# A change to a kernel

A Trainium2 kernel in raw Bass. Each change is traced through the code before it is run; then its result is given, and at the end why.

## The inputs

From the reference program:

~~~python
kernel_name = 'mk_gnn_preln_d1_gnn_r8_6732b0'
~~~

The reference program's inputs, by name, type and shape:

~~~text
x: float32 [12500, 256]
src: int32 [212500]
dst: int32 [212500]
edge_attr_128: float32 [212500, 128]
node_vec1: float32 [12500, 1]
node_vec1_n2: float32 [12500, 1]
L0_gnn_z_in: float32 [512, 256]
L0_gnn_z_out: float32 [512, 256]
L0_gnn_W_cent: float32 [1, 256]
L0_gnn_b_cent: float32 [256]
L0_gnn_W_vor: float32 [1, 256]
L0_gnn_b_vor: float32 [256]
L0_gnn_W_sum: float32 [128, 256]
L0_gnn_b_sum: float32 [256]
~~~

## The kernel

This version passes the check below. Parts that the changes do not touch are left out, as marked.

~~~python
from contextlib import ExitStack
import concourse.bass as bass
from concourse import mybir
ALU = mybir.AluOpType
ACT = mybir.ActivationFunctionType
F32 = mybir.dt.float32
BF16 = mybir.dt.bfloat16
F16 = mybir.dt.float16
I32 = mybir.dt.int32
P = 128
TABLES = 0
QUAD = 4
LOAD_TILES = 5
EDGE_SLOTS = 6
NODE_P = 125
# ... lines 16 to 22 left out
ROW_GROUP = 4
PAIR_ROWS = P * ROW_GROUP
PAIR_SLOTS = 4
STAGE = 2
TABLE_SLOTS = 3
LATE_SLOTS = 14
INDEX_RING = 8
HOT_RING = 3
LOAD_AHEAD = 4
# ... lines 32 to 40 stand in the diff
    E, F = edge.shape
    DEG = z_in.shape[0]
    KZ = DEG // P
    FULL = E // P
    REST = E - FULL * P
    NT = FULL + (REST > 0)
    NQ = -(-NT // QUAD)
    NW = N // NODE_P
    SW = SORT_WINDOWS
    HALVES = NW // SW
    LOC = HALVES * NODE_P
    ROW = F + 1
    NTP = NQ * QUAD
    NLOAD = FULL // LOAD_TILES
    assert N == NW * NODE_P and NODE_P <= P and NW <= P and F == P and NW == HALVES * SW and HALVES == 2 and LOC <= 256
    assert NT % QUAD == 1 and REST > 0 and FULL % LOAD_TILES == 0 and DEG % P == 0
    assert NW % X_WINDOWS == 0 and DEG <= 2048 and sum(SEGMENT_QUADS) == NQ and SW * QUAD <= 512
# ... lines 58 to 68 left out
    sums = nc.dram_tensor("sums", (P, piece0[NS], LOC), F32).ap()
    def tiles(q):
        return range(min(QUAD, NT - q * QUAD))
    def scattered(slot, n):
        return sum(1 for c in range(min(n, FULL)) if c // LOAD_TILES % EDGE_SLOTS == slot)
    key_chunks = [(0, 0, HEAD), (0, HEAD, NTP // 2), (0, NTP // 2, NT), (1, 0, NTP // 2), (1, NTP // 2, NT)]
# ... lines 75 to 94 stand in the diff
    for i in range(SRC_KEYS, KEYS):
        put(quad0[1] + i - SRC_KEYS, ("keys", i, 0))
    for s in range(1, NS):
        put(quad0[s] - 4, ("starts", s, 0))
# ... lines 99 to 104 stand in the diff
            put(q, todo["totals"].pop(0)[1])
        left = [x for x in todo["piece"] if x[0] < s]
        if q >= quad0[s] + LAG and left:
            for _ in range(min(-(-len(left) // max(1, quad0[s + 1] - 4 - q)), len(left))):
                put(q, todo["piece"].pop(0)[1])
        if q >= STATS0 and todo["stats"]:
            put(q, todo["stats"].pop(0)[1])
        while q >= KEYS1 and todo["main"]:
            kind, i = todo["main"][0][1][0], todo["main"][0][0]
            if kind == "z" and todo["stats"]:
# ... lines 115 to 121 stand in the diff
                break
    assert not todo["totals"] and not todo["stats"]
    after = [x[1] for x in todo["piece"]] + [x[1] for x in todo["main"]]
    early = [(s, w) for s in range(2) for w in range(SW)]
    late = [(s, w) for w in range(SW) for s in range(2, NS)]
    tables_in = early + late
    store_start = list(range(0, SW, STORE_WINDOWS)) + [SW]
    with ExitStack() as ctx:
        def sb(name, shape, dt=F32):
            return ctx.enter_context(nc.sbuf_tensor(name, shape, dt))
        def sem(name):
            return ctx.enter_context(nc.semaphore(name))
        base = sb("base", [P, NW, D])
        work = base[:, :, :].rearrange("p a b -> p (a b)")
        src_i = work[:, 0:NT].bitcast(I32)
        dst_i = work[:, NTP:NTP + NT].bitcast(I32)
        edge_ring = sb("edge_ring", [P, EDGE_SLOTS, LOAD_TILES, ROW])
        late_ring = edge_ring[:, :, :, :].rearrange("p a b f -> p (a b f)")[:, 0:LATE_SLOTS * LOC].rearrange(
            "p (a n) -> p a n", n=LOC)
        edge_last = sb("edge_last", [P, ROW])
        key_f = sb("key_f", [P, NTP])
# ... lines 143 to 160 stand in the diff
        ident_h = sb("ident_h", [P, P], F16)
        before_b = sb("before_b", [P, P], BF16)
        after_b = sb("after_b", [P, P], BF16)
        unmark_b = sb("unmark_b", [P, P], BF16)
        ones_b = sb("ones_b", [P, P], BF16)
        ones_f = sb("ones_f", [P, P])
        mark_col = sb("mark_col", [P, 1])
        iota_n = sb("iota_n", [P, LOC])
# ... lines 169 to 178 left out
        lists = sb("lists", [P, 5, SW])
# ... lines 180 to 187 left out
        piece_ring = sb("piece_ring", [P, PAIR_SLOTS, ROW_GROUP, ROW])
        hot_n = sb("hot_n", [P, 2, ROW_GROUP, LOC])
        carry = sb("carry", [P, 2, P])
        stage = sb("stage", [P, 2, STAGE, LOC])
        table_ring = sb("table_ring", [P, TABLE_SLOTS, LOC])
        bins = sb("bins", [P, KZ])
        vec_cols = sb("vec_cols", [P, 2, NW])
        rows_b = sb("rows_b", [P, 5, D])
        w_sb = sb("w_sb", [P, D])
        stats = sb("stats", [P, 2, 6])
# ... lines 198 to 204 stand in the diff
        bank = [ctx.enter_context(nc.psum_tensor(f"bank{i}", [P, 512], F32)) for i in range(8)]
        ps_rank = bank[0][:, 0:SW * QUAD]
# ... lines 207 to 212 stand in the diff
        s_src_in = sem("s_src_in")
        s_dst_in = sem("s_dst_in")
        s_const_in = sem("s_const_in")
        s_z_in = sem("s_z_in")
        s_fill_out = sem("s_fill_out")
        s_edge = [sem(f"s_edge{i}") for i in range(EDGE_SLOTS)]
        s_edge_last = sem("s_edge_last")
        s_x = [sem(f"s_x{i}") for i in range(NW // X_WINDOWS)]
# ... lines 221 to 224 left out
        s_table_in = [sem(f"s_table_in{i}") for i in range(TABLE_SLOTS)]
        s_late_in = [sem(f"s_late_in{i}") for i in range(LATE_SLOTS)]
# ... lines 227 to 243 left out
        s_pos = sem("s_pos")
# ... lines 245 to 247 left out
        s_hot_n = sem("s_hot_n")
        s_piece = sem("s_piece")
        s_carry = sem("s_carry")
        s_staged = sem("s_staged")
        s_hot = sem("s_hot")
        s_count = sem("s_count")
        s_mean = sem("s_mean")
# ... lines 255 to 261 stand in the diff
        s_pre = sem("s_pre")
        s_norm = sem("s_norm")
        s_gate = sem("s_gate")
        s_node = sem("s_node")
        s_y = sem("s_y")
        s_added = sem("s_added")
        def by_partition(ap):
            return ap.rearrange("(p w) d -> p w d", w=NW)
        def wait_scattered(eng, n):
            for slot in range(EDGE_SLOTS):
                if scattered(slot, n):
                    eng.wait_ge(s_scatter[slot], 16 * scattered(slot, n))
            if n > FULL:
                eng.wait_ge(s_scatter_last, 16)
        def wait_sums(eng, n):
            stores = -(-n // STAGE)
            for b in range(2):
                if (stores + 1 - b) // 2:
                    eng.wait_ge(s_sum_out[b], 16 * ((stores + 1 - b) // 2))
        def table_at(j):
            if j < NE:
                return table_ring[:, j % TABLE_SLOTS, :], s_table_in[j % TABLE_SLOTS], 16 * (j // TABLE_SLOTS + 1)
            slot, turn = (j - NE) % LATE_SLOTS, (j - NE) // LATE_SLOTS
            return late_ring[:, slot, :], s_late_in[slot], 16 * (turn + 1)
        def load_table(eng, j):
            s, w = tables_in[j]
# ... lines 288 to 304 stand in the diff
            sp.dma_start(src_i[:, 0:FULL], src[0:FULL * P].rearrange("(p t) -> p t", p=P)).then_inc(s_src_in, 16)
            def load_edges(g):
                if g >= EDGE_SLOTS:
                    sp.wait_ge(s_scatter[g % EDGE_SLOTS], 16 * LOAD_TILES * (g // EDGE_SLOTS))
                sp.dma_start(edge_ring[:, g % EDGE_SLOTS, :, 0:F],
# ... lines 310 to 312 left out
            sp.dma_start(dst_i[:, 0:FULL], dst[0:FULL * P].rearrange("(p t) -> p t", p=P)).then_inc(s_dst_in, 16)
            for g in range(1, EDGE_SLOTS):
                load_edges(g)
            sp.wait_ge(s_cleared, 1)
            sp.dma_start(edge_last[0:REST, 0:F], edge[FULL * P:E, :]).then_inc(s_edge_last, 16)
            for s in range(NS):
                sp.dma_start(area[s][edges_in[s]:edges_in[s] + PAIR_ROWS, :].rearrange("(p k) f -> p (k f)", p=P),
                             fill).then_inc(s_fill_out, 16)
            for k, v in enumerate((cent, vor)):
                sp.dma_start(vec_cols[0:NODE_P, k, :], v.rearrange("(p w) o -> p (w o)", w=NW)).then_inc(s_const_in, 16)
            for k, v in enumerate((w_cent, w_vor, b_cent, b_vor, b_sum)):
                row = v if k < 2 else v.rearrange("(o d) -> o d", o=1)
                sp.dma_start(rows_b[:, k, :], row[0].partition_broadcast(P)).then_inc(s_const_in, 16)
            sp.dma_start(w_sb[:, :], w_sum).then_inc(s_const_in, 16)
# ... lines 327 to 333 stand in the diff
                for p0, p1 in ((0, WIDE_P), (WIDE_P, NODE_P)):
                    sp.dma_start(base[p0:p1, w0:w1, :], by_partition(x)[p0:p1, w0:w1, :]).then_inc(s_x[i], 16)
            def load_piece(s, c):
                n = piece0[s] + c
                if c == 0:
                    sp.wait_ge(s_fill_out, 16 * NS)
                    wait_scattered(sp, min(quad0[s + 1] * QUAD, NT))
                    sp.wait_ge(s_lists, s + 1)
                if n >= PAIR_SLOTS:
                    sp.wait_ge(s_piece, n - PAIR_SLOTS + 1)
                row = sp.value_load(row_i[32 * (s % 2):32 * (s % 2) + 1, c:c + 1], min_val=0, max_val=edges_in[s])
                sp.dma_start(piece_ring[:, n % PAIR_SLOTS, :, :].rearrange("p k f -> p (k f)"),
                             area[s][bass.ds(row, PAIR_ROWS), :].rearrange("(p k) f -> p (k f)", k=ROW_GROUP)
                             ).then_inc(s_piece_in[n % PAIR_SLOTS], 16)
            X0 = quad0[1] + 4
            for q in range(NQ):
# ... lines 350 to 352 left out
                if X0 <= q < X0 + 2 * len(s_x) and (q - X0) % 2 == 0:
                    if q == X0:
                        sp.wait_ge(s_keys, KEYS)
                    x_windows((q - X0) // 2)
                for what, s, i in side[q] + (after if q == NQ - 1 else []):
                    if what == "z":
# ... lines 359 to 370 stand in the diff
            sp.wait_ge(s_out, 16 * 4 * (len(store_start) - 1))
        @block.gpsimd
        def _(pool):
            g = nc.gpsimd
            g.iota(pid[:, :], pattern=[[0, 1]], base=0, channel_multiplier=1,
                   allow_small_or_imprecise_dtypes=True).then_inc(s_made, 1)
            g.iota(iota_n[:, :], pattern=[[1, LOC]], base=0, channel_multiplier=0,
                   allow_small_or_imprecise_dtypes=True).then_inc(s_made, 1)
            g.iota(iota_w[:, :, :, :], pattern=[[1, SW], [0, 2 * QUAD]], base=0, channel_multiplier=0,
                   allow_small_or_imprecise_dtypes=True).then_inc(s_made, 1)
            g.iota(iota_c[:, :], pattern=[[1, CMAX]], base=0, channel_multiplier=0,
                   allow_small_or_imprecise_dtypes=True).then_inc(s_made, 1)
            g.iota(iota_loc[:, :, :, :], pattern=[[1, LOC], [0, 2 * QUAD]], base=0, channel_multiplier=0,
                   allow_small_or_imprecise_dtypes=True).then_inc(s_made, 1)
            g.iota(bins[:, :], pattern=[[P, KZ]], base=0, channel_multiplier=1,
                   allow_small_or_imprecise_dtypes=True).then_inc(s_made, 1)
            for q in range(NQ):
                pool.wait_ge(s_index, q + 1)
                for t in tiles(q):
# ... lines 390 to 392 left out
                    if c < FULL:
                        load, slot, at = c // LOAD_TILES, c // LOAD_TILES % EDGE_SLOTS, c % LOAD_TILES
                        if at == 0:
                            pool.wait_ge(s_row_key, load + 1)
                        g.indirect_dma_start(rows, bass.IndirectOffsetOnAxis(index, 0), edge_ring[:, slot, at, :],
# ... lines 398 to 402 left out
            for j in range(NE, len(tables_in)):
                if tables_in[j][0] < NS - 1:
                    load_table(pool, j)
        @block.vector
        def _(dve):
            v = nc.vector
            chained = [0]
            def mark(ins):
                chained[0] += 1
                ins.then_inc(s_chain, 1)
                return chained[0]
            def need(count):
                dve.wait_ge(s_chain, count)
            def link(ins):
                need(mark(ins))
            link(v.memset(fill, -1.0))
            v.memset(src_i[:, FULL:NT], 0)
            v.memset(dst_i[:, FULL:NT], 0)
            v.memset(edge_last[:, :], 0.0)
            v.memset(halves[:, :, NT:NTP], -1.0)
            v.memset(src_w[:, NT:NTP], -1.0)
            v.memset(key_f[:, NT:NTP], 0.0)
            v.memset(mark_col[:, :], -MARK)
            v.memset(ones_b[:, :], 1.0).then_inc(s_cleared, 1)
            link(v.memset(ones_f[:, :], 1.0))
            dve.wait_ge(s_made, 2)
            v.tensor_scalar(ident[:, :], iota_n[:, 0:P], pid[:, :], None, ALU.is_equal)
            v.tensor_scalar(ident_h[:, :], iota_n[:, 0:P], pid[:, :], None, ALU.is_equal)
            v.tensor_scalar(unmark_b[:, :], iota_n[:, 0:P], pid[:, :], -MARK, ALU.is_equal, ALU.mult)
            v.tensor_scalar(after_b[:, :], iota_n[:, 0:P], pid[:, :], None, ALU.is_le)
            link(v.tensor_scalar(junk[:, :, :].rearrange("p t n -> p (t n)")[:, 0:P], iota_n[:, 0:P], pid[:, :], MARK,
                                 ALU.is_equal, ALU.mult))
# ... lines 435 to 440 stand in the diff
                k, c0, c1 = key_chunks[i]
                whole = (src_i, dst_i)[k][:, c0:c1]
                quot, rest, over = (work[:, (2 + j) * NTP + c0:(2 + j) * NTP + c1] for j in range(3))
                work_i = work[:, 5 * NTP + c0:5 * NTP + c1].bitcast(I32)
                dve.wait_ge((s_src_in, s_dst_in)[k], 32)
                link(v.tensor_scalar(rest, whole, -(NW - 1) / 2, 1.0 / NW, ALU.add, ALU.mult))
                link(v.tensor_copy(work_i, rest))
                link(v.tensor_copy(quot, work_i))
                link(v.scalar_tensor_tensor(out=rest, in0=quot, scalar=-float(NW), in1=whole, op0=ALU.mult, op1=ALU.add))
                link(v.tensor_scalar(over, rest, float(NW), None, ALU.is_ge))
                link(v.tensor_tensor(quot, quot, over, ALU.add))
                link(v.scalar_tensor_tensor(out=rest, in0=over, scalar=-float(NW), in1=rest, op0=ALU.mult, op1=ALU.add))
                link(v.tensor_scalar(over, rest, float(SW), None, ALU.is_ge))
                link(v.scalar_tensor_tensor(out=rest, in0=over, scalar=-float(SW), in1=rest, op0=ALU.mult, op1=ALU.add))
                link(v.scalar_tensor_tensor(out=quot, in0=over, scalar=float(NODE_P), in1=quot, op0=ALU.mult, op1=ALU.add))
                if k == 0:
                    v.scalar_tensor_tensor(out=key_f[:, c0:c1], in0=rest, scalar=256.0, in1=quot,
                                           op0=ALU.mult, op1=ALU.add)
                full = min(c1, FULL) - c0
                for to in (halves[:, 2 + k, :], src_w[:, :])[0:2 - k]:
                    v.tensor_copy(to[:, c0:c0 + full], rest[:, 0:full])
                    if c1 > FULL:
                        v.tensor_scalar(to[:, FULL:NT], rest[:, full:full + 1], valid[:, 0:1], valid[:, 1:2],
                                        ALU.mult, ALU.add)
                v.tensor_copy(halves[:, k, c0:c1], quot).then_inc(s_keys, 1)
                dve.wait_ge(s_keys, i + 1)
            def hot_tiles(to, h):
                return v.tensor_tensor(to, src_w[:, h * QUAD:(h + 1) * QUAD].unsqueeze(1).to_broadcast([P, SW, QUAD]),
                                       iota_w[:, :, 0, :], ALU.is_equal)
            def totals(h):
# ... lines 471 to 473 left out
            def starts(s):
# ... lines 475 to 480 left out
                v.tensor_tensor(start_of[:, s % 2, :], upto[:, 0:SW * QUAD], counts[:, 0:SW * QUAD], ALU.subtract).then_inc(s_starts, 1)
                dve.wait_ge(s_starts, s + 1)
            def make_lists(s):
# ... lines 484 to 487 left out
                many, ends, begins, origin, change = (lists[:, i, :] for i in range(5))
                link(v.scalar_tensor_tensor(out=n_int[:, 0, :], in0=end, scalar=PAIR_ROWS - 1.0, in1=first,
                                            op0=ALU.add, op1=ALU.subtract))
                link(v.tensor_scalar(n_int[:, 1, :], n_int[:, 0, :], -PAIR_ROWS, None, ALU.bitwise_and))
                link(v.tensor_scalar(many, n_int[:, 1, :], 1.0 / PAIR_ROWS, 1.0, ALU.mult, ALU.max))
                link(v.tensor_tensor_scan(ends, ones_f[:, 0:1].to_broadcast([P, SW]), many, 0.0, ALU.mult, ALU.add))
                link(v.tensor_tensor(begins, ends, many, ALU.subtract))
                link(v.scalar_tensor_tensor(out=origin, in0=begins, scalar=-float(PAIR_ROWS), in1=first,
                                            op0=ALU.mult, op1=ALU.add))
                v.tensor_copy(change[:, 0:1], origin[:, 0:1])
                v.tensor_scalar(last_i[:, s, 0:SW - 1], ends[:, 0:SW - 1], piece0[s] - 1.0, None, ALU.add)
                v.memset(last_i[:, s, SW - 1:SW], piece0[s] + C - 1)
                v.tensor_tensor(change[:, 1:SW], origin[:, 1:SW], origin[:, 0:SW - 1], ALU.subtract).then_inc(s_list_row, 1)
                dve.wait_ge(s_list_col, s + 1)
                link(v.tensor_copy(cols[0:SW, :], ps_total[0:SW, 0:2]))
                v.tensor_scalar(step[0:SW, 0:C], iota_c[0:SW, 0:C], cols[0:SW, 0:1], None, ALU.is_ge).then_inc(s_step, 1)
                dve.wait_ge(s_first_row, s + 1)
                link(v.scalar_tensor_tensor(out=row_f[:, 0:C], in0=iota_c[:, 0:C], scalar=float(PAIR_ROWS),
                                            in1=ps_total[:, 0:C], op0=ALU.mult, op1=ALU.add))
                if s >= 2:
                    dve.wait_ge(s_staged, piece0[s - 1])
                at = slice(32 * b, 32 * b + 1)
                v.tensor_scalar(row_i[at, 0:C], row_f[at, 0:C], float(edges_in[s]), None, ALU.min).then_inc(s_first_taken, 1)
                dve.wait_ge(s_window_of, s + 1)
                v.memset(same[:, b, 0:1], 0.0)
                link(v.tensor_scalar(wkey[:, b, 0:C], ps_total[:, 0:C], -1.0, 256.0, ALU.add, ALU.mult))
                v.tensor_tensor(same[:, b, 1:C], wkey[:, b, 1:C], wkey[:, b, 0:C - 1], ALU.is_equal).then_inc(s_lists, 1)
                dve.wait_ge(s_lists, s + 1)
            def piece(s, c):
                n = piece0[s] + c
                if c == 0:
                    dve.wait_ge(s_lists, s + 1)
                dve.wait_ge(s_piece_in[n % PAIR_SLOTS], 16 * (n // PAIR_SLOTS + 1))
# ... lines 521 to 527 stand in the diff
            def hist(h):
                if h >= 2:
                    dve.wait_ge(s_count, h - 1)
                n, c = len(tiles(h)), h * QUAD
                for hot, iota, k, bins_ in ((hot_loc, iota_loc, 0, LOC), (hot_win, iota_w, 2, SW)):
                    last = v.tensor_tensor(hot[:, h % 2, :, :, 0:n],
                                           halves[:, k:k + 2, c:c + n].unsqueeze(1).to_broadcast([P, bins_, 2, n]),
                                           iota[:, :, :, 0:n], ALU.is_equal)
                last.then_inc(s_hot, 1)
            def stat(w):
# ... lines 538 to 540 left out
                    dve.wait_ge(s_mean, w - 1)
                link(v.bn_stats(stats[0:NODE_P, w % 2, :], base[0:NODE_P, w, :]))
                v.bn_aggr(meanvar[0:NODE_P, w, :], stats[0:NODE_P, w % 2, :]).then_inc(s_mean, 1)
                if w == NW - 1:
                    dve.wait_ge(s_mean, NW)
# ... lines 546 to 557 stand in the diff
                dve.wait_ge(s_root, 1)
# ... lines 559 to 567 stand in the diff
                if w >= 2:
# ... lines 569 to 591 stand in the diff
                for part in (gate[0:NODE_P, b, 0:D], gate[0:NODE_P, b, D:2 * D]):
# ... lines 593 to 602 stand in the diff
                v.tensor_tensor(acc, ps_z[b][0:NODE_P, 0:D], acc, ALU.add).then_inc(s_node, 1)
                yield
            def node(w):
                works = ([node_args(w)] if w < NW else []) + ([node_sum(w - 1)] if w > 0 else [])
# ... lines 607 to 613 stand in the diff
                v.tensor_tensor(base[0:NODE_P, w, :], ps_y[n % 2][0:NODE_P, 0:D], base[0:NODE_P, w, :],
                                ALU.add).then_inc(s_added, 1)
            def hot_rows(q):
                if q >= HOT_RING:
                    dve.wait_ge(s_based, q - HOT_RING + 1)
# ... lines 619 to 626 left out
            keys(0)
            dve.wait_ge(s_made, 3)
            for h in range(quad0[1]):
                totals(h)
# ... lines 631 to 633 left out
            for q in range(NQ):
                if q + 1 < NQ:
                    hot_rows(q + 1)
                for what, s, i in side[q] + (after if q == NQ - 1 else []):
                    if what == "keys":
                        keys(s)
                    elif what == "totals":
                        totals(s)
                    elif what == "starts":
                        starts(s)
                    elif what == "lists":
                        make_lists(s)
                    elif what == "hist":
                        hist(s)
                    elif what == "stats":
                        stat(s)
                    elif what == "degrees":
                        degrees()
                    elif what == "node":
                        node(s)
# ... lines 654 to 662 stand in the diff
                if c < pieces[NS - 1]:
                    piece(NS - 1, c)
# ... lines 665 to 671 stand in the diff
            act.wait_ge(s_cleared, 1)
            act.dma_start(src_i[0:REST, FULL:NT], src[FULL * P:E].rearrange("(p t) -> p t", t=1)).then_inc(s_src_in, 16)
            act.dma_start(dst_i[0:REST, FULL:NT], dst[FULL * P:E].rearrange("(p t) -> p t", t=1)).then_inc(s_dst_in, 16)
            def positions(q):
                act.wait_ge(s_rank, q + 1)
# ... lines 677 to 679 left out
                part = ps_rank.rearrange("p (w t) -> p w t", t=QUAD)
                for t in range(QUAD):
                    last = a.activation(junk[:, t, :], part[:, :, t], ACT.Relu, bias=mark_col[:, :],
                                        accum_out=pos_f[:, q % 4, t:t + 1])
                last.then_inc(s_pos, 1)
            def row_keys(g):
                act.wait_ge(s_keys, 1 if (g + 1) * LOAD_TILES <= HEAD else SRC_KEYS)
                act.wait_ge(s_edge[g % EDGE_SLOTS], 16 * (g // EDGE_SLOTS + 1))
                a.activation(edge_ring[:, g % EDGE_SLOTS, :, F], key_f[:, g * LOAD_TILES:(g + 1) * LOAD_TILES],
                             ACT.Copy).then_inc(s_row_key, 1)
            def piece(s, c):
# ... lines 691 to 695 left out
                a.activation(carry[:, n % 2, :], ident[:, :], ACT.Copy,
                             scale=same[:, s % 2, c:c + 1]).then_inc(s_carry, 1)
# ... lines 698 to 701 left out
                a.activation(stage[:, b, n % STAGE, :], ps_piece[n % 2][:, 0:LOC], ACT.Copy).then_inc(s_staged, 1)
# ... lines 703 to 708 left out
            for q in range(NQ):
# ... lines 710 to 713 left out
                if q == NQ - 2:
                    act.wait_ge(s_edge_last, 16)
                    a.activation(edge_last[:, F:ROW], key_f[:, FULL:NT], ACT.Copy).then_inc(s_row_key, 1)
                for what, s, i in side[q] + (after if q == NQ - 1 else []):
                    if what == "degrees":
                        act.wait_ge(s_var, 1)
                        a.activation(rstd[0:NODE_P, 1, :], rstd[0:NODE_P, 0, :], ACT.Sqrt).then_inc(s_root, 1)
# ... lines 721 to 731 stand in the diff
                        piece(s, i)
            ahead = pieces[NS - 1] - SW
            lag = LOAD_LAG
            for c in range(pieces[NS - 1] + lag):
                if c < pieces[NS - 1]:
                    piece(NS - 1, c)
                if c >= ahead + lag:
                    load_table(act, NE + (c - ahead - lag) * LATE + LATE - 1)
        @block.tensor
        def _(pe):
            t_ = nc.tensor
            def totals(h):
# ... lines 744 to 747 left out
                t_.matmul(ps_total[:, 0:SW * QUAD], ones_b[:, :], hot_t[:, h % 2, :, :].rearrange("p w t -> p (w t)"),
                          start=(h == quad0[s]), stop=(h == quad0[s + 1] - 1)).then_inc(s_total, 1)
            def make_lists(s):
                C = pieces[s]
                pe.wait_ge(s_list_row, s + 1)
                t_.matmul(ps_total[0:SW, 0:1], lists[0:1, 2, :], ones_f[0:1, 0:1], start=True, stop=True)
                t_.matmul(ps_total[0:SW, 1:2], lists[0:1, 4, :], ones_f[0:1, 0:1], start=True,
                          stop=True).then_inc(s_list_col, 1)
                pe.wait_ge(s_step, s + 1)
                t_.matmul(ps_total[:, 0:C], cols[0:SW, 1:2].to_broadcast([SW, P]), step[0:SW, 0:C], start=True,
                          stop=True).then_inc(s_first_row, 1)
                pe.wait_ge(s_first_taken, s + 1)
                t_.matmul(ps_total[:, 0:C], ones_f[0:SW, :], step[0:SW, 0:C], start=True,
                          stop=True).then_inc(s_window_of, 1)
            def rank(q):
                s = segment_of(q)
                if q == quad0[s]:
                    pe.wait_ge(s_starts, s + 1)
                    t_.matmul(ps_rank, ident[:, :], start_of[:, s % 2, :], start=True, stop=True)
                pe.wait_ge(s_hot_w, q + 1)
                hot = hot_w[:, q % HOT_RING, :, :].rearrange("p w t -> p (w t)")
                t_.matmul(ps_rank, before_b[:, :], hot, start=False, stop=True,
                          skip_group_check=True).then_inc(s_rank, 1)
            def rebase(q):
                pe.wait_ge(s_pos, q + 1)
                hot = hot_w[:, q % HOT_RING, :, :].rearrange("p w t -> p (w t)")
                t_.matmul(ps_rank, after_b[:, :], hot, start=False, stop=False, skip_group_check=True)
                t_.matmul(ps_rank, unmark_b[:, :], hot, start=False, stop=True, skip_group_check=True).then_inc(s_based, 1)
            def piece(s, c):
# ... lines 777 to 780 left out
                to = ps_piece[n % 2][:, 0:LOC]
                for k in range(ROW_GROUP):
                    last = t_.matmul(to, piece_ring[:, n % PAIR_SLOTS, k, 0:F], hot_n[:, n % 2, k, :], start=(k == 0),
                                     stop=(c == 0 and k == ROW_GROUP - 1))
                if c > 0:
                    pe.wait_ge(s_carry, n + 1)
                    pe.wait_ge(s_staged, n)
                    last = t_.matmul(to, carry[:, n % 2, :], stage[:, (n - 1) // STAGE % 2, (n - 1) % STAGE, :],
                                     start=False, stop=True)
                last.then_inc(s_piece, 1)
            def product(n, i, slots):
                half = i % 2 * NODE_P
                if n >= 2:
                    pe.wait_ge(s_added, n - 1)
                for k, j in enumerate(slots):
                    table, landed, count = table_at(j)
                    pe.wait_ge(landed, count)
                    last = t_.matmul(ps_y[n % 2][0:NODE_P, 0:D], table[:, half:half + NODE_P], w_sb[:, :],
                                     start=(k == 0), stop=(k == len(slots) - 1))
                last.then_inc(s_y, 1)
            def count(h):
                pe.wait_ge(s_hot, h + 1)
                for t in tiles(h):
                    for k, acc in enumerate((ps_out_count, ps_in_count)):
                        c = h * QUAD + t
# ... lines 806 to 829 stand in the diff
            for q in range(NQ):
                rank(q)
                for what, s, i in side[q] + (after if q == NQ - 1 else []):
                    if what == "totals":
                        totals(s)
                    elif what == "lists":
                        make_lists(s)
                    elif what == "hist":
# ... lines 838 to 849 stand in the diff
                            spread_degrees(s + 1)
                        pick_z(s)
# ... lines 852 to 860 stand in the diff
                if c < pieces[NS - 1]:
                    piece(NS - 1, c)
# ... lines 863 to 869 stand in the diff
    import numpy as _np
    import concourse.bacc as _bacc
    from concourse import mybir as _mybir
    from concourse.bass_utils import run_bass_kernel_spmd as _run
    nc = _bacc.Bacc("TRN2", target_bir_lowering=False, num_devices=1)
    arrays, aps = {}, {}
    for name in _INS:
        a = _np.ascontiguousarray(inputs[name])
        arrays[f"in_{name}_dram"] = a
        aps[name] = nc.dram_tensor(f"in_{name}_dram", a.shape, _mybir.dt.from_np(a.dtype), kind="ExternalInput").ap()
    n, d = inputs['x'].shape
    f = inputs['edge_attr_128'].shape[1]
    out = nc.dram_tensor("out_0_dram", (n, d), _mybir.dt.float32, kind="ExternalOutput").ap()
    tables = [nc.dram_tensor(f"table{t}", (n // NODE_P * P, f), _mybir.dt.float32).ap() for t in range(TABLES)]
# ... lines 884 to 888 left out
~~~

## The check

Each version is built for the chip and then run in the instruction-level simulator with its race detector on. The run must end, and the outputs must be finite and agree with the reference within bounds. A version can fail by a data race, a semaphore race, a deadlock, NaN or inf, wrong values, a read of memory that it has not written, or a refusal by the build. The simulator fills memory that was never written with NaN and refuses most reads of bytes that still belong to an earlier tile.

## Change 1, to the kernel above

~~~diff
--- before.py
+++ after.py
@@ -32,9 +32,12 @@
 MARK = 2.0 ** 18
 LOAD_LAG = STAGE + 4
 PRODUCT_LAG = LOAD_LAG + 4
-BUDGET = 4.3
-COST = {"keys": 8.0, "totals": 0.22, "starts": 2.0, "lists": 8.0, "hist": 1.5, "stats": 0.65, "z": 0.0, "degrees": 12.0,
-        "node": 4.6, "piece": 1.5, "table": 0.7}
+BUDGET = 4.9
+BACKLOG = 2.0
+BASE = (0.35, 0.75)
+COST = {"keys": (8.0, 0.0), "totals": (0.2, 0.2), "starts": (2.0, 0.0), "lists": (8.0, 2.0), "hist": (1.35, 1.1),
+        "stats": (0.62, 0.0), "z": (0.0, 0.0), "degrees": (2.0, 1.0), "node": (3.8, 2.9), "piece": (1.15, 1.45),
+        "table": (0.45, 0.55)}
 def gnn_kernel(nc, x, src, dst, edge, cent, vor, z_in, z_out, w_cent, b_cent, w_vor, b_vor, w_sum, b_sum,
                tables, out):
     N, D = x.shape
@@ -75,20 +78,23 @@
     KEYS = len(key_chunks)
     SRC_KEYS = 3
     assert HEAD >= SEGMENT_QUADS[0] * QUAD
+    def window(v):
+        return v // HALVES + v % HALVES * SW
     side = [[] for _ in range(NQ)]
     LAG = INDEX_RING + 2
     todo = {"totals": [(s, ("totals", h, 0)) for s in range(1, NS) for h in range(quad0[s], quad0[s + 1])],
             "piece": [(s, ("piece", s, c)) for s in range(NS - 1) for c in range(pieces[s])],
             "main": ([(0, ("hist", h, 0)) for h in range(NQ)] + [(0, ("z", 0, 0)), (0, ("degrees", 0, 0))]
                      + [(0, ("node", w, 0)) for w in range(NW + 1)]
-                     + [(s, ("table", s, i)) for s in range(2) for i in range(NW)]),
+                     + [(1, ("table", 1, i)) for i in range(NW)]),
             "stats": [(0, ("stats", w, 0)) for w in range(NW)]}
     KEYS1 = quad0[1] + KEYS - SRC_KEYS
     STATS0 = quad0[1] + 50
-    spent = [0.0] * NQ
+    backlog = [0.0, 0.0]
     def put(q, item):
         side[q].append(item)
-        spent[q] += COST[item[0]]
+        for e in range(2):
+            backlog[e] += COST[item[0]][e]
     put(0, ("lists", 0, 0))
     for i in range(1, SRC_KEYS):
         put(i - 1, ("keys", i, 0))
@@ -99,6 +105,8 @@
         put(quad0[s] - 3, ("lists", s, 0))
     for q in range(2, NQ):
         s = segment_of(q)
+        for e in range(2):
+            backlog[e] = max(0.0, backlog[e] + BASE[e] - BUDGET)
         left = [x for x in todo["totals"] if x[0] == s + 1]
         n = -(-len(left) // max(1, quad0[s + 1] - 5 - q)) if s + 1 < NS and q < quad0[s + 1] - 4 else 0
         for _ in range(min(n, len(left))):
@@ -115,7 +123,7 @@
                 break
             if kind == "table" and (any(x[0] <= i for x in todo["piece"]) or q < quad0[i + 1] + LAG):
                 break
-            if spent[q] and spent[q] + COST[kind] > BUDGET:
+            if max(backlog[e] + min(COST[kind][e], BUDGET) for e in range(2)) > BUDGET + BACKLOG:
                 break
             put(q, todo["main"].pop(0)[1])
             if kind in ("z", "degrees"):
@@ -143,18 +151,19 @@
         src_w = sb("src_w", [P, NTP], BF16)
         ZW, NH = 2 * KZ * D, 2 * KZ * NODE_P
         HL, HW = 2 * QUAD * LOC, 2 * QUAD * SW
-        shared = sb("shared", [P, max(NH + 3 * ZW // 2 + ZW, HL + HW + HL // 2 + 2 * NTP)])
+        shared = sb("shared", [P, max(2 * NH + ZW + 6 * D + 2 * NODE_P, HL + HW + HL // 2 + 2 * NTP)])
         def counting(at, n):
             return shared[:, at:at + n].bitcast(BF16)
         hot_loc = counting(0, HL).rearrange("p (b h k t) -> p b h k t", b=2, k=2, t=QUAD)
         hot_win = counting(HL, HW).rearrange("p (b h k t) -> p b h k t", b=2, k=2, t=QUAD)
         iota_loc = counting(HL + HW, HL // 2).rearrange("p (h k t) -> p h k t", k=2, t=QUAD)
         halves = counting(HL + HW + HL // 2, 2 * NTP).rearrange("p (k t) -> p k t", k=4)
-        z_hot = shared[:, 0:NH].bitcast(BF16).rearrange("p (b k i n) -> p b k i n", b=2, i=2, k=KZ)
-        z_parts = shared[:, NH:NH + 3 * ZW // 2].bitcast(BF16).rearrange("p (i n) -> p i n", i=3)
-        z_f = shared[:, NH + 3 * ZW // 2:NH + 3 * ZW // 2 + ZW]
-        gate = z_f[:, 0:4 * D].rearrange("p (b n) -> p b n", b=2)
-        normed = z_f[:, 4 * D:6 * D].rearrange("p (b n) -> p b n", b=2)
+        z_hot = shared[:, 0:2 * NH].rearrange("p (b k n) -> p b k n", b=2, k=KZ)
+        z_sb = shared[:, 2 * NH:2 * NH + ZW]
+        gate = shared[:, 2 * NH + ZW:2 * NH + ZW + 4 * D].rearrange("p (b n) -> p b n", b=2)
+        normed = shared[:, 2 * NH + ZW + 4 * D:2 * NH + ZW + 6 * D].rearrange("p (b n) -> p b n", b=2)
+        deg_all = shared[:, 2 * NH + ZW + 6 * D:2 * NH + ZW + 6 * D + 2 * NODE_P].bitcast(F16).rearrange(
+            "p (b n) -> p b n", b=2)
         hot_w = sb("hot_w", [P, HOT_RING, SW, QUAD], BF16)
         hot_t = sb("hot_t", [P, 2, SW, QUAD], BF16)
         ident = sb("ident", [P, P])
@@ -198,7 +207,7 @@
         meanvar = sb("meanvar", [P, NW, 2])
         rstd = sb("rstd", [P, 3, NW])
         shift = sb("shift", [P, NW])
-        outdeg = sb("outdeg", [P, NW])
+        b_of = sb("b_of", [P, 2, D])
         degc = sb("degc", [P, 2, LOC], F16)
         out_count = sb("out_count", [P, LOC])
         fill = piece_ring[:, 0, :, :].rearrange("p k f -> p (k f)")
@@ -207,6 +216,7 @@
         ps_total = bank[1]
         ps_piece = bank[2:4]
         ps_out_count, ps_in_count = bank[4][0:SW, 0:LOC], bank[5][0:SW, 0:LOC]
+        iota_ps = bank[0][:, 256:256 + LOC]
         ps_deg = [bank[6], bank[4]]
         ps_z = [bank[7], bank[5]]
         ps_y = bank[6:8]
@@ -255,7 +265,8 @@
         s_var = sem("s_var")
         s_root = sem("s_root")
         s_deg = sem("s_deg")
-        s_turned = sem("s_turned")
+        s_deg_all = sem("s_deg_all")
+        s_b_of = sem("s_b_of")
         s_degrow = sem("s_degrow")
         s_zhot = sem("s_zhot")
         s_z = sem("s_z")
@@ -288,17 +299,18 @@
             to, landed, _ = table_at(j)
             if j < NE:
                 if j >= TABLE_SLOTS:
-                    eng.wait_ge(s_y, y_of[j - TABLE_SLOTS])
+                    eng.wait_ge(*used[j - TABLE_SLOTS])
             elif j < NE + LATE_SLOTS:
                 wait_scattered(eng, NT)
             else:
-                eng.wait_ge(s_y, y_of[j - LATE_SLOTS])
+                eng.wait_ge(*used[j - LATE_SLOTS])
             wait_sums(eng, piece0[s] + edges_in[s] // PAIR_ROWS + w + 1)
             at = eng.value_load(last_i[0:1, s, w:w + 1], min_val=0, max_val=piece0[NS] - 1)
             eng.dma_start(to, sums[:, bass.ds(at, 1), :].rearrange("p o f -> p (o f)")).then_inc(landed, 16)
         NE = len(early)
         LATE = NS - 2
-        y_of = [2 * j + 2 for j in range(NE)] + [2 * NE + 2 * ((j - NE) // LATE) + 2 for j in range(NE, len(tables_in))]
+        used = ([(s_z, 2 * w + 2) for w in range(SW)] + [(s_y, 2 * w + 2) for w in range(SW)]
+                + [(s_y, NW + 2 * w + 2) for w in range(SW) for _ in range(LATE)])
         block = ctx.enter_context(nc.Block())
         @block.sync
         def _(sp):
@@ -327,7 +339,7 @@
             def z_tables():
                 sp.wait_ge(s_count, NQ)
                 for k, z in enumerate((z_in, z_out)):
-                    sp.dma_start(z_f[:, k * KZ * D:(k + 1) * KZ * D].rearrange("p (c d) -> p c d", c=KZ),
+                    sp.dma_start(z_sb[:, k * KZ * D:(k + 1) * KZ * D].rearrange("p (c d) -> p c d", c=KZ),
                                  z.rearrange("(c p) d -> p c d", p=P)).then_inc(s_z_in, 16)
             def x_windows(i):
                 w0, w1 = i * X_WINDOWS, (i + 1) * X_WINDOWS
@@ -359,12 +371,14 @@
                         z_tables()
                     elif what == "piece":
                         load_piece(s, i)
+                    elif what == "node" and s < NW and s % 2 == 0:
+                        load_table(sp, s // 2)
                     elif what == "table" and i % 2 == 0:
                         load_table(sp, s * SW + i // 2)
             for c in range(pieces[NS - 1]):
                 load_piece(NS - 1, c)
             for w0, w1 in zip(store_start, store_start[1:]):
-                sp.wait_ge(s_added, 2 * NE + 2 * w1)
+                sp.wait_ge(s_added, NW + 2 * w1)
                 for a, b in ((w0, w1), (SW + w0, SW + w1)):
                     for p0, p1 in ((0, WIDE_P), (WIDE_P, NODE_P)):
                         sp.dma_start(by_partition(out)[p0:p1, a:b, :], base[p0:p1, a:b, :]).then_inc(s_out, 16)
@@ -435,6 +449,7 @@
             v.scalar_tensor_tensor(out=before_b[:, :], in0=iota_n[:, 0:P], scalar=pid[:, :],
                                    in1=junk[:, :, :].rearrange("p t n -> p (t n)")[:, 0:P],
                                    op0=ALU.is_gt, op1=ALU.add)
+            v.tensor_copy(iota_ps, iota_n[:, :])
             link(v.tensor_scalar(valid[:, 0:1], pid[:, :], float(REST), None, ALU.is_lt))
             link(v.tensor_scalar(valid[:, 1:2], valid[:, 0:1], -1.0, None, ALU.add))
             def keys(i):
@@ -521,7 +536,7 @@
                 if n >= 2:
                     dve.wait_ge(s_piece, n - 1)
                 v.scalar_tensor_tensor(out=hot_n[:, n % 2, :, :],
-                                       in0=iota_n[:, :].unsqueeze(1).to_broadcast([P, ROW_GROUP, LOC]),
+                                       in0=iota_ps.unsqueeze(1).to_broadcast([P, ROW_GROUP, LOC]),
                                        scalar=wkey[:, s % 2, c:c + 1],
                                        in1=piece_ring[:, n % PAIR_SLOTS, :, F:ROW].to_broadcast([P, ROW_GROUP, LOC]),
                                        op0=ALU.add, op1=ALU.is_equal).then_inc(s_hot_n, 1)
@@ -546,12 +561,6 @@
                     v.tensor_scalar(rstd[0:NODE_P, 0, :], meanvar[0:NODE_P, :, 1], EPS, None, ALU.add).then_inc(s_var, 1)
             def degrees():
                 dve.wait_ge(s_count, NQ)
-                dve.wait_ge(s_z_in, 32)
-                link(v.tensor_copy(z_parts[:, 0, :], z_f))
-                link(v.tensor_tensor(z_f, z_f, z_parts[:, 0, :], ALU.subtract))
-                link(v.tensor_copy(z_parts[:, 1, :], z_f))
-                link(v.tensor_tensor(z_f, z_f, z_parts[:, 1, :], ALU.subtract))
-                link(v.tensor_copy(z_parts[:, 2, :], z_f))
                 v.tensor_copy(out_count[0:SW, :], ps_out_count)
                 v.tensor_scalar(degc[0:SW, 0, :], ps_in_count, DEG - 1.0, None, ALU.min)
                 v.tensor_scalar(degc[0:SW, 1, :], ps_out_count, DEG - 1.0, None, ALU.min).then_inc(s_deg, 1)
@@ -559,9 +568,7 @@
                 link(v.reciprocal(rstd[0:NODE_P, 2, :], rstd[0:NODE_P, 1, :]))
                 v.scalar_tensor_tensor(out=shift[0:NODE_P, :], in0=meanvar[0:NODE_P, :, 0], scalar=-1.0,
                                        in1=rstd[0:NODE_P, 2, :], op0=ALU.mult, op1=ALU.mult).then_inc(s_deg, 1)
-                dve.wait_ge(s_turned, 1)
-                v.tensor_copy(outdeg[0:NODE_P, :], bank[7][0:NODE_P, 0:NW]).then_inc(s_deg, 1)
-                dve.wait_ge(s_deg, 3)
+                dve.wait_ge(s_deg, 2)
                 dve.wait_ge(s_const_in, 16 * 8)
             def node_args(w):
                 b = w % 2
@@ -569,23 +576,24 @@
                     dve.wait_ge(s_node, w - 1)
                 for k in range(2):
                     last = v.scalar_tensor_tensor(out=gate[0:NODE_P, b, k * D:(k + 1) * D], in0=rows_b[0:NODE_P, k, :],
-                                                  scalar=vec_cols[0:NODE_P, k, w:w + 1], in1=rows_b[0:NODE_P, 2 + k, :],
+                                                  scalar=vec_cols[0:NODE_P, k, window(w):window(w) + 1], in1=rows_b[0:NODE_P, 2 + k, :],
                                                   op0=ALU.mult, op1=ALU.add)
                     if k == 0:
                         yield
                 last.then_inc(s_pre, 1)
                 yield
-                dve.wait_ge(s_degrow, w + 1)
+                dve.wait_ge(s_deg_all, w + 1)
                 if w >= 2:
                     dve.wait_ge(s_z, w - 1)
-                deg = ps_deg[b][:, 0:2 * NODE_P].unsqueeze(1)
-                v.tensor_tensor(z_hot[:, b, :, :, :].rearrange("p k i n -> p k (i n)"),
-                                deg.to_broadcast([P, KZ, 2 * NODE_P]),
-                                bins[:, :].unsqueeze(2).to_broadcast([P, KZ, 2 * NODE_P]), ALU.is_equal).then_inc(s_zhot, 1)
+                for i in range(KZ):
+                    last = v.tensor_scalar(z_hot[:, b, i, :], deg_all[:, b, :], bins[:, i:i + 1], None, ALU.is_equal)
+                    if i % 2 == 1 and i + 1 < KZ:
+                        yield
+                last.then_inc(s_zhot, 1)
                 yield
             def node_sum(w):
                 b = w % 2
-                acc = base[0:NODE_P, w, :]
+                acc = base[0:NODE_P, window(w), :]
                 dve.wait_ge(s_norm, w + 1)
                 m = mark(v.tensor_tensor(acc, acc, normed[0:NODE_P, b, :], ALU.add))
                 dve.wait_ge(s_gate, w + 1)
@@ -593,10 +601,6 @@
                     yield
                     need(m)
                     m = mark(v.tensor_tensor(acc, acc, part, ALU.add))
-                yield
-                need(m)
-                m = mark(v.scalar_tensor_tensor(out=acc, in0=rows_b[0:NODE_P, 4, :], scalar=outdeg[0:NODE_P, w:w + 1],
-                                                in1=acc, op0=ALU.mult, op1=ALU.add))
                 yield
                 need(m)
                 dve.wait_ge(s_z, w + 1)
@@ -607,7 +611,7 @@
                 while works:
                     works = [x for x in works if next(x, "done") != "done"]
             def add_product(n, i, before):
-                w = i // 2 + i % 2 * SW
+                w = window(i)
                 dve.wait_ge(s_y, n + 1)
                 if before:
                     dve.wait_ge(s_added, before)
@@ -654,9 +658,9 @@
                     elif what == "piece":
                         piece(s, i)
                     elif what == "table":
-                        if s == 0 and i == 0:
+                        if i == 0:
                             dve.wait_ge(s_node, NW)
-                        add_product(s * NW + i, i, i + 1 if s else 0)
+                        add_product(i, i, 0)
                 index(q)
             ahead = pieces[NS - 1] - SW
             for c in range(pieces[NS - 1] + PRODUCT_LAG):
@@ -665,7 +669,7 @@
                 if c >= ahead + PRODUCT_LAG:
                     w = c - ahead - PRODUCT_LAG
                     for i in (2 * w, 2 * w + 1):
-                        add_product(2 * NE + i, i, NW + i + 1)
+                        add_product(NW + i, i, i + 1)
         @block.scalar
         def _(act):
             a = nc.scalar
@@ -721,11 +725,19 @@
                     elif what == "node" and s < NW:
                         b = s % 2
                         if s == 0:
-                            act.wait_ge(s_deg, 3)
+                            act.wait_ge(s_deg, 2)
                         if s >= 2:
                             act.wait_ge(s_node, s - 1)
-                        a.activation(normed[0:NODE_P, b, :], base[0:NODE_P, s, :], ACT.Relu, bias=shift[0:NODE_P, s:s + 1],
-                                     scale=rstd[0:NODE_P, 2, s:s + 1]).then_inc(s_norm, 1)
+                        w = window(s)
+                        act.wait_ge(s_degrow, s + 1)
+                        a.activation(deg_all[:, b, :], ps_deg[b][:, 0:2 * NODE_P], ACT.Copy).then_inc(s_deg_all, 1)
+                        if s % 2 == 0:
+                            if s >= 4:
+                                act.wait_ge(s_z, s - 2)
+                            a.activation(b_of[0:SW, s // 2 % 2, :], rows_b[0:SW, 4, :], ACT.Copy,
+                                         scale=ident[0:SW, s // 2:s // 2 + 1]).then_inc(s_b_of, 1)
+                        a.activation(normed[0:NODE_P, b, :], base[0:NODE_P, w, :], ACT.Relu, bias=shift[0:NODE_P, w:w + 1],
+                                     scale=rstd[0:NODE_P, 2, w:w + 1]).then_inc(s_norm, 1)
                         act.wait_ge(s_pre, s + 1)
                         a.activation(gate[0:NODE_P, b, :], gate[0:NODE_P, b, :], ACT.Sigmoid).then_inc(s_gate, 1)
                     elif what == "piece":
@@ -806,24 +818,31 @@
                         last = t_.matmul(acc, hot_win[:, h % 2, :, k, t], hot_loc[:, h % 2, :, k, t],
                                          start=(c == 0), stop=(c == NT - 1))
                 last.then_inc(s_count, 1)
-            def spread_degrees(w):
-                if w >= 2:
-                    pe.wait_ge(s_zhot, w - 1)
-                half = w // SW * NODE_P
-                t_.matmul(ps_deg[w % 2][:, 0:2 * NODE_P], ident_h[0:SW, w % SW:w % SW + 1].to_broadcast([SW, P]),
+            def spread_degrees(v):
+                w, half = v // 2, v % 2 * NODE_P
+                if v >= 2:
+                    pe.wait_ge(s_deg_all, v - 1)
+                t_.matmul(ps_deg[v % 2][:, 0:2 * NODE_P], ident_h[0:SW, w:w + 1].to_broadcast([SW, P]),
                           degc[0:SW, :, half:half + NODE_P], start=True, stop=True).then_inc(s_degrow, 1)
-            def pick_z(w):
-                pe.wait_ge(s_zhot, w + 1)
-                if w >= 2:
-                    pe.wait_ge(s_node, w - 1)
-                b, n = w % 2, 0
+            def pick_z(v):
+                w, half = v // 2, v % 2 * NODE_P
+                to = ps_z[v % 2][0:NODE_P, 0:D]
+                if v == 0:
+                    pe.wait_ge(s_z_in, 32)
+                    pe.wait_ge(s_const_in, 16 * 8)
+                if v >= 2:
+                    pe.wait_ge(s_node, v - 1)
+                table, landed, count = table_at(w)
+                pe.wait_ge(landed, count)
+                t_.matmul(to, table[:, half:half + NODE_P], w_sb[:, :], start=True, stop=False)
+                pe.wait_ge(s_b_of, w + 1)
+                t_.matmul(to, out_count[0:SW, half:half + NODE_P], b_of[0:SW, w % 2, :], start=False, stop=False)
+                pe.wait_ge(s_zhot, v + 1)
                 for k in range(2):
                     for c in range(KZ):
-                        for part in range(3):
-                            at = (k * KZ + c) * D
-                            last = t_.matmul(ps_z[b][0:NODE_P, 0:D], z_hot[:, b, c, k, :], z_parts[:, part, at:at + D],
-                                             start=(n == 0), stop=(n == 6 * KZ - 1))
-                            n += 1
+                        at = (k * KZ + c) * D
+                        last = t_.matmul(to, z_hot[:, v % 2, c, k * NODE_P:(k + 1) * NODE_P], z_sb[:, at:at + D],
+                                         start=False, stop=(k == 1 and c == KZ - 1))
                 last.then_inc(s_z, 1)
             for h in range(quad0[1]):
                 totals(h)
@@ -838,12 +857,6 @@
                         count(s)
                     elif what == "degrees":
                         pe.wait_ge(s_deg, 1)
-                        for half in range(HALVES):
-                            last = t_.matmul(bank[7][0:NODE_P, half * SW:(half + 1) * SW],
-                                             out_count[0:SW, half * NODE_P:(half + 1) * NODE_P], ident[0:SW, 0:SW],
-                                             start=True, stop=True)
-                        last.then_inc(s_turned, 1)
-                        pe.wait_ge(s_deg, 3)
                         spread_degrees(0)
                     elif what == "node" and s < NW:
                         if s + 1 < NW:
@@ -852,9 +865,9 @@
                     elif what == "piece":
                         piece(s, i)
                     elif what == "table":
-                        if s == 0 and i == 0:
+                        if i == 0:
                             pe.wait_ge(s_node, NW)
-                        product(s * NW + i, i, [s * SW + i // 2])
+                        product(i, i, [s * SW + i // 2])
                 rebase(q)
             ahead = pieces[NS - 1] - SW
             for c in range(pieces[NS - 1] + PRODUCT_LAG):
@@ -863,7 +876,7 @@
                 if c >= ahead + PRODUCT_LAG:
                     w = c - ahead - PRODUCT_LAG
                     for i in (2 * w, 2 * w + 1):
-                        product(2 * NE + i, i, range(NE + w * LATE, NE + (w + 1) * LATE))
+                        product(NW + i, i, range(NE + w * LATE, NE + (w + 1) * LATE))
 _INS = ['x', 'src', 'dst', 'edge_attr_128', 'node_vec1', 'node_vec1_n2', 'L0_gnn_z_in', 'L0_gnn_z_out',
         'L0_gnn_W_cent', 'L0_gnn_b_cent', 'L0_gnn_W_vor', 'L0_gnn_b_vor', 'L0_gnn_W_sum', 'L0_gnn_b_sum']
 def kernel(**inputs):
~~~

### Trace

1. Hunks in order.
- Constants and `COST`: per-engine costs; `BUDGET`, `BACKLOG`, `BASE`.
- Schedule: `window(v)`, tables of segment 0 dropped from `main`, `spent` becomes `backlog`.
- `shared`: new `z_hot` (fp32), `z_sb`, `gate`, `normed`, `deg_all` (F16).
- `outdeg` replaced by `b_of`; `iota_ps` in `bank[0]`, columns 256 to 505.
- `s_turned` removed; `s_deg_all`, `s_b_of` added.
- `load_table`: `used` pairs replace `y_of`; SP loads a table at each even node; final store counts change.
- DVE: copies iota to PSUM, `piece` reads it, `degrees` shortened, `node_args`, `node_sum` and `add_product` changed.
- ACT: copies degrees, makes `b_of`, uses `window(s)`.
- PE: `spread_degrees`, `pick_z` and `product` numbering; transposing matmuls removed.

2. `window(v) = v // 2 + v % 2 * SW`. v = 0, 1, 2 gives 0, SW, 1; v = NW-1 gives 2*SW-1. This is a permutation, used alike in `node_args`, `node_sum`, ACT and `add_product`. `v // 2` selects the table and `v % 2 * NODE_P` its half. Addressing agrees.

3. Space in `shared`. `z_hot` needs 2*KZ*250 = 500*KZ words and 2*NH = 500*KZ. `z_sb` takes ZW, then 4D, 2D, and 2*NODE_P = 250 words, which are 500 F16 values for `[P, 2, 250]`. The views fit in the allocation without overlap. Degrees are capped at DEG-1 ≤ 2047, exact in F16.

4. Do these views overwrite counting data still in use? The z DMA waits `sp.wait_ge(s_count, NQ)`. `z_hot` and `gate` follow DVE's `wait_ge(s_count, NQ)`. `deg_all` follows `s_degrow`, then PE's `s_deg` wait, then that same DVE wait. Closed.

5. Node counters. v=0: ACT waits `s_degrow >= 1`, raises `s_deg_all` to 1; DVE builds `z_hot` and raises `s_zhot`; PE raises `s_z`. v=2: `spread_degrees(2)` waits `s_deg_all >= 1`, the reader of that bank. ACT overwrites `deg_all[:, 0]` after `s_node >= 1`, which follows `s_z >= 1` and hence the `z_hot` reads. v=NW-1 spreads nothing further. No cycle appears: DVE's `node(w)` includes `node_sum(w-1)`, while ACT at w needs only `s_node >= w-1`.

6. `b_of` slots. At s=4, slot 0 is rewritten after `s_z >= 2`, past v=0 and v=1. PE waits `s_b_of >= w+1`. The product with `out_count` puts the out-degree times `b_sum` in each row, as `outdeg` did. One `start=True` opens the group, and all later matmuls have `start=False`; both operands are fp32.

7. Who orders `rows_b` before ACT reads it? The new read is `a.activation(b_of[0:SW, s // 2 % 2, :], rows_b[0:SW, 4, :], ACT.Copy, ...)`. Its DMA increments `s_const_in`, eight DMAs, 128 in all. ACT's printed waits at s=0 are `s_deg >= 2` and `s_degrow >= 1`. DVE raises `s_deg` to 2 at `shift` and only afterwards runs `dve.wait_ge(s_const_in, 16 * 8)`. PE raises `s_degrow` after `s_deg >= 1`, also before its own new wait on `s_const_in` in `pick_z(0)`. `act.wait_ge(s_pre, s + 1)`, which would carry DVE's const wait, stands after the `b_of` activation. None of the node waits ahead of that read is on `s_const_in`.

8. Could the quad loop order it? With `degrees` at quad q, DVE runs `hot_rows(q + 1)` before the side items. `rank(q + 1)` needs only that, so ACT at q+1 can proceed without DVE's const wait. With node 0 at q+2 or later, `hot_rows(q + 2)` comes after the const wait and would close it through `s_hot_w` and `s_rank`. The cost test for node 0 after `degrees` is about 3.8 plus a small backlog against 6.9, so q+1 is the likely place. ACT's lines 710 to 713 are left out.

9. Could an earlier DMA do so? `x_windows` DMAs come later on SP and `s_x` is presumably awaited by `stat`. The Trainium skill's DMA page says completion is not FIFO per issuing engine, so coming later on SP does not by itself let `s_x` speak for `rows_b`. In time the constants land long before, but that is no ordering. The suspicion stands as a possible missing edge.

10. `iota_ps`. Bytes: ps_rank uses columns 0 to SW*QUAD-1; NW ≤ 128 makes SW ≤ 64, so at most 256 columns. No byte overlap, and 256+250 = 506 fits the bank. The copy waits on `s_made >= 2` and precedes linked instructions; `start=True` clears bits, not data. One PSUM tensor input in `scalar_tensor_tensor` is legal.

11. Are the accesses to the bank ordered? DVE's `piece` reads all partitions of `bank[0]` inside quad q. PE's `rank(q)` writes `ps_rank` in `bank[0]` after only `s_hot_w >= q+1`, raised in DVE's quad q-1. DVE's waits in `piece` are `s_lists`, `s_piece_in` and `s_piece`; none names `s_rank` or `s_based`. For a middle quad, PE can issue `t_.matmul(ps_rank, before_b[:, :], hot, ...)` while DVE streams 4*250 elements of iota. ACT's `positions` reads the same bank likewise, and `rebase(q)` needs only `s_pos`. The PSUM page of the Trainium skill says different engines on one bank and quadrant collide even on disjoint columns. Here TensorE write meets VectorE read, unordered. Formerly the operand was `iota_n` in SBUF.

12. Table loads. SP at node 2j waits `used[j - 3] = (s_z, 2*(j-3)+2)`, then sums of segment 0. j=3 waits `s_z >= 2`, met by nodes 0 and 1. Could SP block on sums whose pieces it has not loaded? The printed guard about pieces covers only `table`. Nodes follow all stats, from quad0[1]+50 at one per quad, while segment 0's pieces are placed by quad0[2]-4 at the latest. The segment lengths are left out, so this stays open.

13. Product counts. Early n=i ends at NW-1; late n = NW+i, `used` gives NW+2w+2, and stores wait NW+2*w1. `add_product(NW + i, i, i + 1)` waits for the early add of that window. The counts agree.

14. Weighing. The bank sharing of step 11 occurs in repeated quads and no wait closes it. Step 7 is a second missing order, dependent on node 0's quad. Both are data races; a stall from step 12 is possible but unproven. Arithmetic and counters otherwise hold. The forecast is a data race, most likely the PSUM bank 0 conflict between DVE's iota read and PE's rank matmuls. The doubt lies in how finely the detector treats banks and DMA order.

Verdict before the run: it fails with a data race (chance of passing: 36 in 100).

### Result

The version failed with a data race.

~~~text
PsumBankConflict: PSUM bank conflict (core 0): PE WRITE(bank0) and the earlier DVE READ(bank0) both use PSUM bank 0, partitions 0-31, and nothing orders them: the earlier instruction is DVE instruction #466 and engine PE is only synchronized with DVE instructions through #462.
Prior Instruction I-19361 : DVE TensorScalarPtr wait:S[s_piece_in0]>=16 out=[dt.float32@hot_n_set:[[2000, 128], [1, 1000]]] in=[dt.float32@bank0_set+256:[[512, 128], [0, 4], [1, 250]], dt.float32@wkey_set:[[452, 128], [1, 1]], dt.float32@piece_ring_set+128:[[2064, 128], [129, 4], [0, 250]]] op0=AluOpType.add reverse0=False op1=AluOpType.is_equal reverse1=False apply_transpose=False is_tensor_scalar_addr=False is_scalar_tensor_tensor=True is_tensor_tensor_scan=False negate_second_output=False  update:S[s_hot_n]++1
Current Instruction I-37586 :  PE Matmult wait:S[s_pos]>=35 out=[dt.float32@bank0_set:[[512, 128], [1, 200]]] in=[dt.bfloat16@hot_w_set+200:[[600, 128], [1, 200]], dt.bfloat16@after_b_set:[[128, 128], [1, 128]]] start_tensor_calc=False stop_tensor_calc=False tile_size=(128, 128) tile_position=(0, 0) 
~~~

## Trying a fix

Step 11 found this: DVE #466 is `piece` reading `iota_ps` at `bank0_set+256`; PE's `after_b` matmul in `rebase`, `s_pos>=35`, knows DVE only through #462. PE uses every bank, so the operand returns to SBUF. Step 7's missing `s_const_in` wait is added too.

~~~diff
--- before.py
+++ after.py
@@ -217,5 +217,4 @@
         ps_piece = bank[2:4]
         ps_out_count, ps_in_count = bank[4][0:SW, 0:LOC], bank[5][0:SW, 0:LOC]
-        iota_ps = bank[0][:, 256:256 + LOC]
         ps_deg = [bank[6], bank[4]]
         ps_z = [bank[7], bank[5]]
@@ -450,5 +449,4 @@
                                    in1=junk[:, :, :].rearrange("p t n -> p (t n)")[:, 0:P],
                                    op0=ALU.is_gt, op1=ALU.add)
-            v.tensor_copy(iota_ps, iota_n[:, :])
             link(v.tensor_scalar(valid[:, 0:1], pid[:, :], float(REST), None, ALU.is_lt))
             link(v.tensor_scalar(valid[:, 1:2], valid[:, 0:1], -1.0, None, ALU.add))
@@ -537,5 +535,5 @@
                     dve.wait_ge(s_piece, n - 1)
                 v.scalar_tensor_tensor(out=hot_n[:, n % 2, :, :],
-                                       in0=iota_ps.unsqueeze(1).to_broadcast([P, ROW_GROUP, LOC]),
+                                       in0=iota_n[:, :].unsqueeze(1).to_broadcast([P, ROW_GROUP, LOC]),
                                        scalar=wkey[:, s % 2, c:c + 1],
                                        in1=piece_ring[:, n % PAIR_SLOTS, :, F:ROW].to_broadcast([P, ROW_GROUP, LOC]),
@@ -727,4 +725,5 @@
                         if s == 0:
                             act.wait_ge(s_deg, 2)
+                            act.wait_ge(s_const_in, 16 * 8)
                         if s >= 2:
                             act.wait_ge(s_node, s - 1)
~~~

With `iota_n` as the operand, DVE's `piece` no longer touches bank 0, so PE's rank matmuls have no such reader. ACT's wait for 128 covers exactly the eight constant DMAs, issued on SP before any table load, so it adds no cycle. The bank and node counters agree on a recount. The main risk is a stall that the race hid: SP's early segment 0 table loads wait for sums whose pieces may come later in the schedule. Chance of passing: 83 in 100.

The patched version passed the check.

The run confirms that taking iota off bank 0 ends the reported conflict; the patched version was not run on a chip. That part cures the fault and gives up only the change's iota copy in PSUM. "Step 7's missing `s_const_in` wait" guesses at left-out ACT lines 710 to 713: no run reported that read or tested the wait alone, so it may be more order than needed. No stall appeared.

## Why change 1 failed

The deciding rule, from the PSUM page of the Trainium skill, goes by bank and quadrant: two engines must be kept apart there even when their columns are disjoint. Before the change the operand was `iota_n` in SBUF, so DVE's `piece` did not touch bank 0 and needed no wait against PE over that bank. On a chip an overlap raises `PSUM_COLLISION` and can corrupt the read, so the fault would harm there too.

The trace in hindsight. The forecast was right, and step 11 decided it. It led with the `before_b` matmul of `rank`; the message names `after_b` in `rebase`, whose lone `s_pos` wait the step also noted.

Step 14 goes too far in counting the `rows_b` read as a second data race. Step 8 rested on left-out ACT lines and a cost guess, and no run reported that read. The patched version's added wait orders it in any case, so its pass does not show that the order was missing.

Step 12's possible stall did not occur in the patched version, whose early table loads are the same.

To carry over. When an operand moves from SBUF into spare columns of a PSUM bank, list every engine that accesses that bank in the same 32-partition quadrant, and check that waits order each cross-engine pair, directly or through other engines; disjoint columns do not help.
